# A change to a kernel

A Trainium2 kernel in raw Bass. Each change is traced through the code before it is run; then its result is given, and at the end why.

## The inputs

From the reference program:

~~~python
kernel_name = 'mk_hybrid_d1_jaxref_r8_8ed3bf'
~~~

The reference program's inputs, by name, type and shape:

~~~text
L0_attn_a_hidden_tokens: float32 [2, 2048, 128]
L0_attn_a_W_in: float32 [128, 644]
L0_attn_a_conv_w: float32 [384, 4]
L0_attn_a_conv_b: float32 [384]
L0_attn_a_dt_bias: float32 [4]
L0_attn_a_A_log: float32 [4]
L0_attn_a_D_param: float32 [4]
L0_attn_a_norm_w: float32 [256]
L0_attn_a_W_out: float32 [256, 128]
L0_attn_a_rms_w: float32 [128]
L0_attn_a_mlp_w1: float32 [128, 512]
L0_attn_a_mlp_b1: float32 [512]
L0_attn_a_mlp_w2: float32 [512, 128]
L0_attn_a_mlp_b2: float32 [128]
L0_attn_b_W1: float32 [64, 128]
L0_attn_b_b1: float32 [128]
L0_attn_b_W2: float32 [128, 128]
L0_attn_b_b2: float32 [128]
L0_ffn_weight: float32 [128, 128]
L0_ffn_bias: float32 [128]
~~~

## The kernel

This version passes the check below. Parts that the changes do not touch are left out, as marked.

~~~python
from contextlib import ExitStack
import numpy as np
import concourse.bass as bass
from concourse import mybir
F32 = mybir.dt.float32
I32 = mybir.dt.int32
ALU = mybir.AluOpType
ACT = mybir.ActivationFunctionType
AX_X = mybir.AxisListType.X
P = 128
B, T, D = 2, 2048, 128
C = T // P
S = T // P
# ... lines 14 to 26 left out
def run_steps(eng, count, body):
    body(0, 0)
    body(1, 1)
    with eng.Fori(1, count // 2 - 1) as pair:
# ... lines 31 to 38 left out
class Order:
    def __init__(self, eng, sem):
        self.eng, self.sem, self.value = eng, sem, 0
    def add(self, ins):
        ins.then_inc(self.sem, 1)
        self.value = self.value + 1
    def wait(self, but=0):
        self.eng.wait_ge(self.sem, self.value - but)
    def then(self, ins):
        self.add(ins)
        self.wait()
    def steps(self, count, body):
        start, per = self.value, [None]
        def one(i, u):
# ... lines 53 to 55 left out
            if isinstance(i, int):
                n = self.value - before
                if per[0] is None:
                    per[0] = n
                assert per[0] == n
        run_steps(self.eng, count, one)
        self.value = start + per[0] * count
def build(nc, x, w_in, conv_w, conv_b, dt_bias, a_log, d_param, norm_w, w_out, rms_w, mlp_w1, mlp_b1,
          mlp_w2, mlp_b2, f_w1, f_b1, f_w2, f_b2, q_w, q_b, masks, dft, idft, pos, out):
    ctx = ExitStack()
    with ctx:
# ... lines 67 to 97 left out
        Z = view(reg_zt, 0, "p (k r c) -> p k r c", k=S, r=2, c=B * D)
        TZ = view(reg_xt, 0, "p (k r c) -> p k r c", k=S, r=2, c=B * D)
# ... lines 100 to 122 left out
        XD4 = view(reg_xt, 4096, "p (u n) -> p u n", u=2, n=512)
        QV = view(reg_xt, 5120, "p (u n) -> p u n", u=2, n=512)
        QM = view(reg_xt, 6144, "p (u n) -> p u n", u=2, n=512)
        XQ = view(reg_xt, 7168, "p (u n) -> p u n", u=2, n=512)
# ... lines 127 to 175 left out
        flags = sb("flags", [P, 2])
        qs = sb("qs", [P, 2, 2, 16])
# ... lines 178 to 184 left out
        fs_ready, to_turn, turned = sem("fs_ready"), sem("to_turn"), sem("turned")
# ... lines 186 to 214 left out
        v_ready = [sem(f"v{n}_ready") for n in range(2)]
        q_ready = [sem(f"q{n}_ready") for n in range(2)]
        qt_psum = [sem(f"q{n}t_psum") for n in range(2)]
# ... lines 218 to 221 left out
        n3_ready, s1_psum, z_ready, fft_dve, fft_pool, s1i_psum, x3_ready = (
            sem(n) for n in ("n3_ready", "s1_psum", "z_ready", "fft_dve", "fft_pool", "s1i_psum", "x3_ready"))
# ... lines 224 to 226 left out
        def _(sp):
            def row(dst, src):
                return sp.dma_start(dst, src.rearrange("(o n) -> o n", o=1).broadcast_to((P, src.shape[0])))
            for dst, src in ((POS, pos), (FW1[:, :], f_w1), (FB1[:, :], f_b1.rearrange("(p o) -> p o", o=1)),
                             (FW2[:, :], f_w2)):
                sp.dma_start(dst, src).then_inc(ld_filter, 16)
# ... lines 233 to 241 left out
            sp.dma_start(G, dft.rearrange("p (s r k) -> p s r k", s=S, r=2)).then_inc(ld_g0, 16)
            row(ALB[:, :], a_log).then_inc(ld_params, 16)
            row(DPB[:, :], d_param).then_inc(ld_params, 16)
            sp.dma_start(NW[:, :], norm_w.rearrange("(m p) -> p m", p=P), allow_slow_non_contiguous=True).then_inc(ld_params, 16)
            sp.dma_start(WO[:, :, :], w_out.rearrange("(m p) n -> p m n", p=P)).then_inc(ld_params, 16)
            sp.dma_start(RW[:, :], rms_w.rearrange("(p o) -> p o", o=1)).then_inc(ld_params, 16)
            sp.dma_start(W1[:, :], mlp_w1).then_inc(ld_params, 16)
            sp.dma_start(B1[:, :], mlp_b1.rearrange("(m p) -> p m", p=P), allow_slow_non_contiguous=True).then_inc(ld_params, 16)
            sp.dma_start(W2[:, :, :], mlp_w2.rearrange("(m p) n -> p m n", p=P)).then_inc(ld_params, 16)
            row(B2[:, :], mlp_b2).then_inc(ld_params, 16)
            sp.dma_start(QW[:, :], q_w).then_inc(ld_params, 16)
            row(QB[:, :], q_b).then_inc(ld_params, 16)
            sp.wait_ge(ln1_ready, 1)
            for b in range(B):
                sp.dma_start(ln_dram[b].rearrange("c p n -> p c n"), LNN[:, :, b, :]).then_inc(ln_stored, 16)
            sp.wait_ge(ln_stored, 16 * B)
            for b in range(B):
                sp.dma_start(LNP[:, :, b, :],
                             ln_dram[b].rearrange("c p n -> (c p) n").rearrange("(p s) n -> p s n", s=S))\
                    .then_inc(ld_ln, 16)
            sp.wait_ge(fs_ready, 1)
            for b in range(B):
                sp.dma_start(XP[:, :, b, :], x[b].rearrange("(p s) d -> p s d", s=S)).then_inc(ld_xp, 16)
            for i in range(C):
                sp.wait_ge(mo_ready, i + 1)
                for b in range(B):
                    sp.dma_start(MP[i * (P // S):(i + 1) * (P // S), :, b, :],
                                 MO[:, i % 2, b, :]).then_inc(mo_stored[i % 2], 16)
            for b in range(B):
                sp.dma_start(X2[:, :, b, :], x[b].rearrange("(p s) d -> p s d", s=S)).then_inc(ld_x2, 16)
            for u in range(2):
                sp.wait_ge(mo_stored[u], 16 * B * C // 2)
            sp.dma_start(G, dft.rearrange("p (s r k) -> p s r k", s=S, r=2)).then_inc(ld_g, 16)
            sp.dma_start(GI, idft.rearrange("p (s r k) -> p s r k", s=S, r=2)).then_inc(ld_gi, 16)
            out_v = out.rearrange("b (p i s) d -> i b p s d", i=S // 2, s=2)
            def store_out(i, u):
                sp.wait_ge(ffn_done[1], i + 1)
                for b in range(B):
                    sp.dma_start(out_v[i, b, :, :, :],
                                 YO[:, u, :].rearrange("p (s b d) -> p s b d", s=2, b=B)[:, :, b, :])\
                        .then_inc(stored[u], 16)
# ... lines 283 to 301 stand in the diff
        TURNED = [(k, s0) for k in range(1, 4) for s0 in range(1, 4)]
# ... lines 303 to 311 stand in the diff
            else:
                for n, (k, s0) in enumerate(TURNED):
                    order.add(eng.tensor_scalar(tmp[:, n, :, c0:c1], z[:, 4 * k + s0, :, c0:c1],
                                                twiddle(k, s0, sg)[1], None, ALU.mult))
                order.wait()
                if not fused:
                    for k, s0 in TURNED:
                        a = z[:, 4 * k + s0, :, c0:c1]
                        order.add(eng.tensor_scalar(a, a, twiddle(k, s0, sg)[0], None, ALU.mult))
                    order.wait()
            for n, (k, s0) in enumerate(TURNED):
                cs = twiddle(k, s0, sg)[0]
                if helped:
                    eng.wait_ge(turned, before + n + 1)
                for r, op in ((0, ALU.add), (1, ALU.subtract)):
                    a, t = z[:, 4 * k + s0, r, c0:c1], tmp[:, n, 1 - r, c0:c1]
                    if fused:
                        order.add(eng.scalar_tensor_tensor(out=a, in0=a, scalar=cs, in1=t, op0=ALU.mult, op1=op))
                    else:
# ... lines 331 to 337 stand in the diff
            for b in range(B):
                lo, hi = max(c0, b * D), min(c1, (b + 1) * D)
                if lo < hi:
                    parts.append((slice(lo, hi), slice(lo - b * D, hi - b * D)))
            for c, f in parts:
                order.add(eng.tensor_tensor(tmp[:, :, 0, c], a[:, :, 1, c], FS[:, :, 1, f], ALU.mult))
                order.add(eng.tensor_tensor(tmp[:, :, 1, c], a[:, :, 0, c], FS[:, :, 1, f], ALU.mult))
            order.wait()
            for c, f in parts:
                for r in range(2):
                    order.add(eng.tensor_tensor(a[:, :, r, c], a[:, :, r, c], FS[:, :, 0, f], ALU.mult))
            order.wait()
            for c, f in parts:
                order.add(eng.tensor_tensor(dst[:, :, 0, c], a[:, :, 0, c], tmp[:, :, 0, c], ALU.subtract))
                order.add(eng.tensor_tensor(dst[:, :, 1, c], a[:, :, 1, c], tmp[:, :, 1, c], ALU.add))
            order.wait()
        X_SPLIT = B * D - POOL_COLS
        TILES = S // 2
        def stage_of(i, lag):
            return i - lag if 0 <= i - lag < TILES else None
        def rows4(i):
            return reg_xp[:, :].rearrange("p (i k d) -> p i k d", k=4, d=D)[:, i, :, :]
        def inverse_bank(s):
            return bank[s if s < S // 2 else 4 + s % 4]
        def blocks_of(a):
            return a.rearrange("p (n k) -> p n k", k=BLK)
        def wide_blocks(a):
            return a.unsqueeze(2).broadcast_to((P, a.shape[1], BLK))
        @block.gpsimd
        def _(pool):
            order = Order(pool, pool_order)
            def own_instruction():
                pool.wait_ge(consts_ready, 2)
            pool.memset(ONES[:, :], 1.0).then_inc(consts_ready, 1)
            pool.memset(HS[:, :, :], 0.0).then_inc(consts_ready, 1)
            pool.memset(UT[:, 0, :, 0:3], 0.0).then_inc(hist0_ready, 1)
            pool.wait_ge(zf_ready, S // 2)
            dft16(order, ZF, TF, FS, 1, (0, D), False)
            pool.memset(flags[:, 0:1], 0.0).then_inc(fs_ready, 1)
            pool.wait_ge(ld_proj, 16 * N_PROJ)
# ... lines 378 to 423 left out
                    stage(i + 2, u)
            run_steps(pool, C, scan)
            gate(C - 1, 1)
            def h_tail_step(i, u):
                own_instruction()
                pool.wait_ge(h_scaled, i + 1)
                pool.tensor_tensor(MP[:, i + S // 2, :, 0:D], MP[:, i + S // 2, :, 0:D], XP[:, i + S // 2, :, :],
                                   ALU.add).then_inc(h_tail, 1)
            run_steps(pool, S // 2, h_tail_step)
            pool.wait_ge(ld_x2, 16 * B)
            def mlp_residual(j):
                rt = RT[:, j % 2].rearrange("p (s b) d -> p s b d", b=B)
                if 2 * j < S // 2:
                    pool.wait_ge(h_rows, 2 * j + 2)
                else:
                    pool.wait_ge(h_tail, 2 * j + 2 - S // 2)
                if j >= 2:
                    pool.wait_ge(x1_ready, j - 1)
                order.then(pool.tensor_tensor(rt, X2[:, 2 * j:2 * j + 2], MP[:, 2 * j:2 * j + 2, :, 0:D], ALU.add))
                pool.tensor_tensor(RT[:, j % 2], RT[:, j % 2], B2[:, :].unsqueeze(1).broadcast_to((P, 4, D)),
                                   ALU.add).then_inc(rt_ready, 1)
            def quantised(j, n):
                u = j % 2
                pool.wait_ge(v_ready[n], j + 1)
                if j >= 2:
                    pool.wait_ge(qt_psum[n], j - 1)
                order.then(pool.tensor_tensor(QV[:, u, :], QV[:, u, :], QM[:, u, :], ALU.subtract))
                pool.tensor_tensor(blocks_of(XQ[:, u, :]), blocks_of(QV[:, u, :]), wide_blocks(qs[:, u, 0, :]),
                                   ALU.mult).then_inc(q_ready[n], 1)
            def ffn_residual(j, n):
                if j >= 2:
                    pool.wait_ge(ffn_done[n], j - 1)
                pool.tensor_tensor(RQ[:, j % 2, :].rearrange("p (k d) -> p k d", d=D), rows4(j),
                                   QB[:, :].unsqueeze(1).broadcast_to((P, 4, D)), ALU.add).then_inc(res_ready[n], 1)
            for i in range(TILES + 1):
                m, x, q = (stage_of(i, lag) for lag in (0, 1, 2))
                if m is not None:
                    mlp_residual(m)
                if q is not None:
                    quantised(q, 0)
# ... lines 464 to 479 stand in the diff
        def _(dve):
            order = Order(dve, dve_order)
            var_all, ST_all = var, ST
            def rsqrt(v, y, t=st_t[0], beside=lambda k: None):
                order.then(dve.tensor_scalar(t[:, :].bitcast(I32), v[:, :].bitcast(I32), 1, None,
                                             ALU.logical_shift_right))
                order.then(dve.tensor_scalar(y[:, :].bitcast(I32), t[:, :].bitcast(I32), -1.0,
                                             float(0x5f3759df), ALU.mult, ALU.add))
                for _ in range(3):
                    order.add(dve.tensor_tensor(t[:, :], y[:, :], y[:, :], ALU.mult))
                    beside(_)
                    order.wait()
                    order.then(dve.scalar_tensor_tensor(out=t[:, :], in0=t[:, :], scalar=-0.5, in1=v[:, :],
                                                        op0=ALU.mult, op1=ALU.mult))
                    order.then(dve.scalar_tensor_tensor(out=y[:, :], in0=t[:, :], scalar=1.5, in1=y[:, :],
                                                        op0=ALU.add, op1=ALU.mult))
            def moments(m, squares=False, cols=slice(0, 32)):
                a, b, c = (t[:, cols] for t in st_t)
                m, var, ST = m[:, cols], var_all[:, cols], ST_all[:, cols, :]
                order.add(dve.tensor_tensor(a[:, :], ST[:, :, 1], ST[:, :, 4], ALU.add))
                order.add(dve.tensor_tensor(b[:, :], ST[:, :, 1], ST[:, :, 4], ALU.subtract))
                order.then(dve.tensor_tensor(c[:, :], ST[:, :, 2], ST[:, :, 5], ALU.add))
                order.add(dve.tensor_scalar(m[:, :], a[:, :], 0.5, None, ALU.mult))
                order.add(dve.tensor_scalar(c[:, :], c[:, :], 1.0 / D, EPS, ALU.mult, ALU.add))
                order.then(dve.scalar_tensor_tensor(out=b[:, :], in0=b[:, :], scalar=0.25, in1=b[:, :],
                                                    op0=ALU.mult, op1=ALU.mult))
                order.then(dve.tensor_tensor(var[:, :], b[:, :], c[:, :], ALU.add))
                if squares:
                    order.then(dve.tensor_tensor(b[:, :], m[:, :], m[:, :], ALU.mult))
                    order.then(dve.tensor_tensor(var[:, :], var[:, :], b[:, :], ALU.add))
            def quantise(src, v, m, sc, inv, beside=lambda k: None):
                def then(k, ins):
                    order.add(ins)
                    done = order.value
                    beside(k)
                    dve.wait_ge(dve_order, done)
                then(0, dve.tensor_reduce(sc, blocks_of(src), AX_X, ALU.max, apply_absolute_value=True))
                then(1, dve.tensor_scalar(sc, sc, 1.0 / 7.5, 1e-30, ALU.mult, ALU.max))
                then(2, dve.reciprocal(inv, sc))
                then(3, dve.tensor_tensor(blocks_of(v), blocks_of(src), wide_blocks(inv), ALU.mult))
                then(4, dve.tensor_scalar(m.bitcast(I32), v.bitcast(I32), 0x7f800000, None, ALU.bitwise_and))
                then(5, dve.tensor_scalar(m, m, 1.0, 1.5 * 2.0 ** 20, ALU.max, ALU.mult))
                return dve.tensor_tensor(v, v, m, ALU.add)
# ... lines 523 to 532 left out
            order.wait()
            dve.wait_ge(ld_proj, 16 * N_PROJ)
            for k in range(TAPS):
                ins = dve.tensor_tensor(WC[:, k, :], WI[:, 2 * DIN:2 * DIN + 2 * NS], CWB[:, :, k], ALU.mult)
# ... lines 537 to 550 left out
            def conv(i, u):
# ... lines 552 to 560 left out
                for k in range(1, TAPS):
                    for m in range(2):
                        order.wait(1)
                        ins = dve.scalar_tensor_tensor(out=XC[:, u, m], in0=raw(m, k), scalar=CW[:, m, k:k + 1],
# ... lines 565 to 588 left out
            order.then(quantise(QW[:, :], SQ[:, 0, 0:P], SQ[:, 0, P:], qs[:, 0, 0, 0:NB], qs[:, 0, 1, 0:NB]))
            order.then(dve.tensor_tensor(SQ[:, 0, 0:P], SQ[:, 0, 0:P], SQ[:, 0, P:], ALU.subtract))
            dve.tensor_tensor(blocks_of(QW[:, :]), blocks_of(SQ[:, 0, 0:P]), wide_blocks(qs[:, 0, 0, 0:NB]),
                              ALU.mult).then_inc(wq_ready, 1)
            dve.wait_ge(dt_log, 1)
            order.then(dve.scalar_tensor_tensor(out=DT[:, :, :, :], in0=DTR[:, :, :, :], scalar=0.0,
# ... lines 595 to 605 left out
            def operands(i, u):
# ... lines 607 to 616 left out
                for b in range(B):
                    dve.wait_ge(exp_ready, 2 * i + b + 1)
                    ins = dve.tensor_tensor(MT[:, u, b], ES[:, u, b], GM[:, b, :].unsqueeze(1).broadcast_to((P, NH, P)),
                                            ALU.mult)
                ins.then_inc(operands_ready, 1)
            def results(i, u):
# ... lines 623 to 632 left out
                for b in range(B):
                    ins = dve.tensor_tensor(YN[:, u, b], bank[7 - 2 * b][:, 0:256].rearrange("p (h d) -> p h d", d=HD),
# ... lines 635 to 652 left out
            order.then(dve.tensor_scalar(var[:, :], MP[:, :, :, D:D + 1].rearrange("p s b o -> p (s b o)"),
                                         1.0 / DIN, EPS, ALU.mult, ALU.add))
            rsqrt(var, rgate)
            dve.memset(flags[:, 1:2], 0.0).then_inc(rgate_ready, 1)
# ... lines 657 to 661 left out
            def h_step(i, u):
                for b in range(B):
                    ins = dve.scalar_tensor_tensor(out=MP[:, i, b, 0:D], in0=MP[:, i, b, 0:D],
                                                   scalar=col(rgate, i, b), in1=XP[:, i, b, :],
                                                   op0=ALU.mult, op1=ALU.add)
                ins.then_inc(h_rows, 1)
                if reused(i, 1):
                    dve.wait_ge(h_rows, i)
                    row_stats(MP, i - 1)
            run_steps(dve, S // 2, h_step)
            dve.wait_ge(h_rows, S // 2)
            order.then(row_stats(MP, S // 2 - 1))
            moments(mean, squares=True, cols=slice(0, S))
            def tail_stats(s):
                dve.wait_ge(h_tail, s - S // 2 + 1)
                order.add(row_stats(MP, s))
            rsqrt(var[:, 0:S], rstd[:, 0:S], st_t[0][:, 0:S], lambda k: tail_stats(S // 2 + k))
            def hn(j, k):
                if k == 0 and j >= 2:
                    dve.wait_ge(hnt_psum, j - 1)
                ins = dve.tensor_scalar(HN[:, j % 2, k, :], MP[:, 2 * j + k // B, k % B, 0:D],
                                        rstd[:, 4 * j + k:4 * j + k + 1], None, ALU.mult)
                if k == 3:
                    ins.then_inc(hn_ready, 1)
            def mlp_out(j):
                dve.wait_ge(down_ready, j + 1)
                dve.wait_ge(rt_ready, j + 1)
                dve.tensor_tensor(rows4(j), bank[3][:, :].rearrange("p (k d) -> p k d", d=D), RT[:, j % 2], ALU.add)\
                    .then_inc(x1_ready, 1)
            def ffn_out(j):
                dve.wait_ge(ffn_psum[0], j + 1)
                dve.wait_ge(res_ready[0], j + 1)
                dve.tensor_tensor(rows4(j), bank[5][:, :].rearrange("p (k d) -> p k d", d=D),
                                  RQ[:, j % 2, :].rearrange("p (k d) -> p k d", d=D), ALU.add)\
                    .then_inc(ffn_done[0], 1)
            def row_moments(j, done, at, rows):
                dve.wait_ge(done, j + 1)
                for k in rows:
                    ins = dve.bn_stats(ST[:, at + k, :], rows4(j)[:, k, :])
                order.add(ins)
            def quant(j, n, beside=lambda k: None):
                u = j % 2
# ... lines 704 to 711 stand in the diff
            for s in range(S // 2 + 3, S):
                tail_stats(s)
            order.wait()
            moments(mean, squares=True, cols=slice(S, 2 * S))
            rsqrt(var[:, S:], rstd[:, S:], st_t[0][:, S:])
            for i in range(TILES + 3):
                nxt, x, q, f = (stage_of(i, lag) for lag in (-2, 1, 2, 3))
                def beside(k):
                    if x is not None:
                        if k == 0:
                            mlp_out(x)
                        if k in (1, 2):
                            row_moments(x, x1_ready, 0, (2 * k - 2, 2 * k - 1))
                    if f is not None:
                        if k == 3:
                            ffn_out(f)
                        if k in (4, 5):
                            row_moments(f, ffn_done[0], 4, (2 * k - 8, 2 * k - 7))
                if q is not None and q < TILES - 1:
                    quant(q, 0, beside)
                else:
                    for k in range(6):
                        beside(k)
                def hn_beside(k):
                    if nxt is not None:
                        hn(nxt, k)
                if x is None and f is None:
                    for k in range(4):
                        hn_beside(k)
                    continue
                order.wait()
                cols = slice(0 if x is not None else 4, 8 if f is not None else 4)
                nm, rs = rows_nmr[:, i % 2, cols], rows_rstd[:, i % 2, cols]
                moments(mean, cols=cols)
                rsqrt(var[:, cols], rs, st_t[0][:, cols], hn_beside)
                hn_beside(3)
                dve.scalar_tensor_tensor(out=nm, in0=mean[:, cols], scalar=-1.0, in1=rs, op0=ALU.mult, op1=ALU.mult)\
                    .then_inc(rows_ln, 1)
                dve.wait_ge(rows_ln, max(i, 1))
                if f is not None:
                    if f >= 2:
                        dve.wait_ge(s1_psum, 2 * f - 2)
                    for k in range(4):
# ... lines 755 to 769 stand in the diff
                                  XP[:, s, :, :], ALU.add).then_inc(x3_ready, 1)
            def x3_moments(s):
                dve.wait_ge(x3_ready, s + 1)
                for b in range(B):
                    ins = dve.bn_stats(ST[:, 2 * s + b, :], XP[:, s, b, :])
                order.add(ins)
            def factors(cols):
                order.wait()
                moments(mean, cols=cols)
                rsqrt(var[:, cols], rstd[:, cols], st_t[0][:, cols])
                dve.scalar_tensor_tensor(out=nmr[:, cols], in0=mean[:, cols], scalar=-1.0, in1=rstd[:, cols],
                                         op0=ALU.mult, op1=ALU.mult).then_inc(lnq_ready, 1)
            def finish(j):
                u = j % 2
                dve.wait_ge(ffn_psum[1], j + 1)
                dve.wait_ge(res_ready[1], j + 1)
                if j >= 2:
                    dve.wait_ge(stored[u], 8 * B * (j - u))
                dve.tensor_tensor(YO[:, u, :], bank[2 + u][:, :], RQ[:, u, :], ALU.add)\
                    .then_inc(ffn_done[1], 1)
            for s in range(S // 2):
                x3(s)
                if s >= 1:
                    x3_moments(s - 1)
            x3_moments(S // 2 - 1)
            factors(slice(0, S))
            for i in range(TILES + 2):
                q, f = stage_of(i, 0), stage_of(i, 2)
                def beside(k):
                    s = S // 2 + 4 * q + k
                    if k < 4:
                        x3(s)
                    if 1 <= k < 5:
                        x3_moments(s - 1)
                if i == 2:
                    factors(slice(S, 2 * S))
                if q is not None and q < 2:
                    quant(q, 1, beside)
                elif q is not None:
                    quant(q, 1, lambda k: finish(f) if k == 3 else None)
                else:
                    finish(f)
        @block.scalar
        def _(act):
# ... lines 814 to 944 left out
            def xhat(j, n, factors):
                if j >= 2:
                    act.wait_ge(v_ready[n], j - 1)
                for k in range(4):
                    nm, rs = factors(k)
                    ins = act.activation(XD4[:, j % 2, k * D:(k + 1) * D], rows4(j)[:, k, :], ACT.Identity,
                                         bias=nm, scale=rs)
                ins.then_inc(xhat_ready[n], 1)
            def take_q(j, n, src):
                act.wait_ge(qt_psum[n], j + 1)
                if j >= 2:
                    act.wait_ge(ffn_psum[n], j - 1)
                act.activation(XDT[:, j % 2, :], src[:, :], ACT.Copy).then_inc(qt_ready[n], 1)
            def take_z(s):
                act.wait_ge(s1_psum, s + 1)
                act.activation(Z[:, s, :, :].rearrange("p r c -> p (r c)"), bank[6 + s % 2][:, :], ACT.Copy)\
                    .then_inc(z_ready, 1)
            act.wait_ge(rgate_ready, 1)
            def h_scale(i, u):
                for b in range(B):
                    ins = act.activation(MP[:, i + S // 2, b, 0:D], MP[:, i + S // 2, b, 0:D], ACT.Copy,
                                         scale=rgate[:, :].rearrange("p (s b) -> p s b", b=B)[:, i + S // 2, b:b + 1])
                ins.then_inc(h_scaled, 1)
            run_steps(act, S // 2, h_scale)
            take_hnt(0)
            for i in range(TILES + 4):
                m, nxt, x, t, z = (stage_of(i, lag) for lag in (0, -1, 1, 2, 4))
                for f in range(FM):
                    if m is not None:
                        mlp_silu(m, f)
                    if z is not None and f < 2:
                        take_z(2 * z + f)
                if nxt is not None:
                    take_hnt(nxt)
                if x is not None:
                    act.wait_ge(rows_ln, i)
                    xhat(x, 0, lambda k: (rows_nmr[:, i % 2, k:k + 1], rows_rstd[:, i % 2, k:k + 1]))
                if t is not None and t < TILES - 1:
                    take_q(t, 0, bank[4])
                if x == TILES - 1:
                    take_q(x, 0, bank[4])
            c = slice(X_SPLIT, B * D)
            for n_turn, sg in enumerate((1, -1)):
                act.wait_ge(to_turn, n_turn + 1)
                for n, (k, s0) in enumerate(TURNED):
                    cs, sn = twiddle(k, s0, sg)
                    a = Z[:, 4 * k + s0, :, c]
                    act.activation(TZ[:, n, :, c], a, ACT.Copy, scale=sn)
                    act.activation(a, a, ACT.Copy, scale=cs).then_inc(turned, 1)
            for i in range(TILES + 2):
                x, t = stage_of(i, 0), stage_of(i, 2)
                if x is not None:
                    act.wait_ge(lnq_ready, 1 if x < TILES // 2 else 2)
                    xhat(x, 1, lambda k: (nmr[:, 4 * x + k:4 * x + k + 1], rstd[:, 4 * x + k:4 * x + k + 1]))
                if t is not None:
                    take_q(t, 1, bank[t % 2])
        @block.tensor
        def _(pe):
            pe.wait_ge(ld_filter, 16 * N_FILTER)
            for q in range(4):
                pe.matmul(bank[q][:, :], FW1[:, :], POS[:, q * 512:(q + 1) * 512], start=True, stop=True)\
                    .then_inc(f1_ready, 1)
            for q in range(4):
                pe.wait_ge(gelu_ready, q + 1)
                for s in range(4 * q, 4 * q + 4):
                    mm = pe.matmul(bank[4 + q][:, (s % 4) * D:(s % 4 + 1) * D], FHT[:, s * P:(s + 1) * P],
                                   FW2[:, :], start=True, stop=True)
                mm.then_inc(f2_ready, 1)
            pe.wait_ge(ld_g0, 16)
            for q in range(S // 2):
                pe.wait_ge(filt_ready, q // 2 + 1)
                if q >= 4:
                    pe.wait_ge(zf_ready, q - 3)
                for s in (2 * q, 2 * q + 1):
                    for r in range(2):
                        o = (s % 2) * 256 + r * P
                        mm = pe.matmul(bank[q % 4][:, o:o + P], G[:, s, r, :], FILT[:, s, :], start=True, stop=True)
                mm.then_inc(f3_ready, 1)
            pe.wait_ge(ld_proj, 16 * N_PROJ)
            pe.wait_ge(weights_ready, 1)
            pe.wait_ge(zf_ready, S // 2)
            def turn(i, u):
                pe.wait_ge(un_ready, i + 1)
                if reused(i, 1):
                    pe.wait_ge(ut_ready, i)
                for b in range(B):
                    mm = pe.transpose(bank[7][:, b * P:(b + 1) * P], UN[:, u, b, :], IDENT)
                mm.then_inc(unt_ready, 1)
            def project(i, u):
                pe.wait_ge(ut_ready, i + 1)
                if reused(i, 1):
                    pe.wait_ge(z_silu, i)
# ... lines 1037 to 1156 left out
            pe.wait_ge(intra_read, C)
            pe.transpose(bank[7][:, 256:384], QW[:, :], IDENT).then_inc(wqt_ready, 1)
            pe.wait_ge(wdt_ready, 1)
            def hn_turn(j):
                pe.wait_ge(hn_ready, j + 1)
                if j >= 1:
                    pe.wait_ge(hnt_ready, j)
                for k in range(4):
                    mm = pe.transpose(bank[0][:, k * P:(k + 1) * P], HN[:, j % 2, k, :], IDENT)
                mm.then_inc(hnt_psum, 1)
            def up(j):
                pe.wait_ge(hnt_ready, j + 1)
                for f in range(FM):
                    if FM * j + f >= 2:
                        pe.wait_ge(h1_ready, FM * j + f - 1)
                    pe.matmul(bank[1 + f % 2][:, :], W1[:, f * P:(f + 1) * P],
                              HNT[:, :, :].rearrange("p k n -> p (k n)"), start=True, stop=True)\
                        .then_inc(up_ready, 1)
            def down(j):
                pe.wait_ge(h1_ready, FM * (j + 1))
                if j >= 1:
                    pe.wait_ge(x1_ready, j)
                for k in range(4):
                    for f in range(FM):
                        mm = pe.matmul(bank[3][:, k * D:(k + 1) * D], H1T[:, f, k * P:(k + 1) * P], W2[:, f, :],
                                       start=(f == 0), stop=(f == FM - 1))
                mm.then_inc(down_ready, 1)
            def q_turn(j, n, dst, before):
                pe.wait_ge(q_ready[n], j + 1)
                if before > 0:
                    pe.wait_ge(qt_ready[n], before)
                for k in range(4):
                    mm = pe.transpose(dst[:, k * P:(k + 1) * P], XQ[:, j % 2, k * D:(k + 1) * D], IDENT)
                mm.then_inc(qt_psum[n], 1)
            def product(j, n, dst, before):
                pe.wait_ge(qt_ready[n], j + 1)
                if before > 0:
                    pe.wait_ge(ffn_done[n], before)
                for k in range(4):
                    mm = pe.matmul(dst[:, k * D:(k + 1) * D], XDT[:, j % 2, k * P:(k + 1) * P], WDT[:, :],
# ... lines 1197 to 1203 stand in the diff
                    mm = pe.matmul(bank[6 + s % 2][:, r * 256:(r + 1) * 256], G[:, s, r, :], N3[:, s // 2 % 2, s % 2, :],
                                   start=True, stop=True)
                mm.then_inc(s1_psum, 1)
            hn_turn(0)
            pe.wait_ge(ld_g, 16)
            for i in range(TILES + 3):
                m, nxt, q, z = (stage_of(i, lag) for lag in (0, -1, 2, 3))
                if m is not None:
                    up(m)
                if nxt is not None:
                    hn_turn(nxt)
                if m is not None:
                    down(m)
                if q is not None and q < TILES - 1:
                    q_turn(q, 0, bank[4], q)
                if z is not None:
                    first_stage(2 * z)
                    first_stage(2 * z + 1)
                if q is not None and q < TILES - 1:
                    product(q, 0, bank[5], q)
                if i == TILES:
# ... lines 1225 to 1233 stand in the diff
                    mm = pe.matmul(inverse_bank(s)[:, 0:256], GI[:, s, r, :], Z[:, s, r, :], start=(r == 0), stop=(r == 1))
                mm.then_inc(s1i_psum, 1)
            for s in range(S):
                last_stage(s)
            for j in range(TILES):
                q_turn(j, 1, bank[j % 2], j - 1)
                product(j, 1, bank[2 + j % 2], j - 1)
def constants():
    i = np.arange(P)
    masks = np.concatenate([np.eye(P), i[:, None] <= i[None, :], i[:, None] > i[None, :]], axis=1)
    k = i + 0.25
    s = np.arange(S)
    ang = 2 * np.pi * (k[None, None, :] * i[:, None, None] / P + k[None, None, :] * s[None, :, None] / T)
    fwd = np.stack([np.cos(ang), -np.sin(ang)], axis=2)
    inv = np.stack([np.cos(ang), -np.sin(ang)], axis=2).transpose(3, 1, 2, 0) / T
    t = np.arange(T, dtype=np.float32)[:, None]
    div = np.exp(np.arange(0, FQ, 2, dtype=np.float32) * np.float32(-np.log(np.float32(10000.0)) / FQ))
    a = (t * div.astype(np.float32)).astype(np.float32)
    pe = np.zeros((T, FQ))
    pe[:, 0::2], pe[:, 1::2] = np.sin(a.astype(np.float64)), np.cos(a.astype(np.float64))
    pos = pe.reshape(P, S, FQ).transpose(2, 1, 0).reshape(FQ, T)
    f = lambda z: np.ascontiguousarray(z, dtype=np.float32)
    return {"masks": f(masks), "dft": f(fwd.reshape(P, -1)), "idft": f(inv.reshape(P, -1)), "pos": f(pos)}
_INS = ['L0_attn_a_hidden_tokens', 'L0_attn_a_W_in', 'L0_attn_a_conv_w', 'L0_attn_a_conv_b', 'L0_attn_a_dt_bias',
        'L0_attn_a_A_log', 'L0_attn_a_D_param', 'L0_attn_a_norm_w', 'L0_attn_a_W_out', 'L0_attn_a_rms_w',
        'L0_attn_a_mlp_w1', 'L0_attn_a_mlp_b1', 'L0_attn_a_mlp_w2', 'L0_attn_a_mlp_b2', 'L0_attn_b_W1',
        'L0_attn_b_b1', 'L0_attn_b_W2', 'L0_attn_b_b2', 'L0_ffn_weight', 'L0_ffn_bias']
def kernel(**inputs):
    import numpy as _np
    import concourse.bacc as _bacc
    from concourse import mybir as _mybir
    from concourse.bass_utils import run_bass_kernel_spmd as _run
    nc = _bacc.Bacc("TRN2", target_bir_lowering=False, num_devices=1)
    arrays, args = {}, []
    named = [(n, _np.ascontiguousarray(inputs[n])) for n in _INS] + list(constants().items())
    for name, a in named:
        arrays[f"in_{name}_dram"] = a
        args.append(nc.dram_tensor(f"in_{name}_dram", a.shape, _mybir.dt.from_np(a.dtype), kind="ExternalInput").ap())
    args.append(nc.dram_tensor("out_0_dram", (B, T, D), F32, kind="ExternalOutput").ap())
    build(nc, *args)
    r = _run(nc, [arrays], core_ids=[0])
    return r.results[0]["out_0_dram"]
~~~

## The check

Each version is built for the chip and then run in the instruction-level simulator with its race detector on. The run must end, and the outputs must be finite and agree with the reference within bounds. A version can fail by a data race, a semaphore race, a deadlock, NaN or inf, wrong values, a read of memory that it has not written, or a refusal by the build. The simulator fills memory that was never written with NaN and refuses most reads of bytes that still belong to an earlier tile. The race detector takes semaphore waits and drains, with what follows from them, as order. Queue order serves between TensorE's matmuls and transposes, except in the row-tile case below; on another engine it does not order a compute instruction's write after an earlier compute instruction's read, whatever the distance. It also counts as data races, when nothing orders them, two engines on one PSUM bank and 32-partition quadrant, reads included; two matmuls from different row tiles of one tiling mode into one bank and quadrant; and two Pool instructions in which different Q7 cores both read or both write the same 16 partitions, the cores being counted from each operand's start partition. A wait on an engine's compute instruction covers its earlier compute instructions. Most reads of SBUF or PSUM bytes last written under another tensor's name are refused, padding included.

## Change 1, to the kernel above

~~~diff
--- before.py
+++ after.py
@@ -283,19 +283,28 @@
             run_steps(sp, S // 2, store_out)
             for u in range(2):
                 sp.wait_ge(stored[u], 16 * B * S // 4)
-        def butterflies(order, ins4, tmp, dst, sg, cols):
+        def butterflies(order, ins4, tmp, dst, sg, cols, arrived=None, block_done=None):
             eng, (c0, c1) = order.eng, cols
             t = [tmp[:, 4 * j:4 * j + 4, :, c0:c1] for j in range(4)]
             d = [dst[:, 4 * j:4 * j + 4, :, c0:c1] for j in range(4)]
-            for j in range(2):
-                order.add(eng.tensor_tensor(t[j], ins4[j], ins4[j + 2], ALU.add))
-                order.add(eng.tensor_tensor(t[2 + j], ins4[j], ins4[j + 2], ALU.subtract))
+            for j, part in ((0, slice(0, 4)), (1, slice(0, 4))) if arrived is None else (
+                    (0, slice(0, 4)), (1, slice(0, 2)), (1, slice(2, 4))):
+                if arrived is not None:
+                    arrived(S // 2 + 4 * j + part.stop)
+                order.add(eng.tensor_tensor(t[j][:, part], ins4[j][:, part], ins4[j + 2][:, part], ALU.add))
+                order.add(eng.tensor_tensor(t[2 + j][:, part], ins4[j][:, part], ins4[j + 2][:, part], ALU.subtract))
             order.wait()
+            up, down = (ALU.add, ALU.subtract) if sg > 0 else (ALU.subtract, ALU.add)
             order.add(eng.tensor_tensor(d[0], t[0], t[1], ALU.add))
+            order.add(eng.tensor_tensor(d[1][:, :, 0], t[2][:, :, 0], t[3][:, :, 1], up))
+            if block_done is not None:
+                order.wait(1)
+                block_done()
+            order.add(eng.tensor_tensor(d[1][:, :, 1], t[2][:, :, 1], t[3][:, :, 0], down))
             order.add(eng.tensor_tensor(d[2], t[0], t[1], ALU.subtract))
-            up, down = (ALU.add, ALU.subtract) if sg > 0 else (ALU.subtract, ALU.add)
-            order.add(eng.tensor_tensor(d[1][:, :, 0], t[2][:, :, 0], t[3][:, :, 1], up))
-            order.add(eng.tensor_tensor(d[1][:, :, 1], t[2][:, :, 1], t[3][:, :, 0], down))
+            if block_done is not None:
+                order.wait(1)
+                block_done()
             order.add(eng.tensor_tensor(d[3][:, :, 0], t[2][:, :, 0], t[3][:, :, 1], down))
             order.add(eng.tensor_tensor(d[3][:, :, 1], t[2][:, :, 1], t[3][:, :, 0], up))
             order.wait()
@@ -303,9 +312,9 @@
         def twiddle(k, s0, sg):
             ang = 2 * np.pi * k * s0 / 16
             return float(np.cos(ang)), sg * float(np.sin(ang))
-        def dft16(order, z, tmp, dst, sg, cols, fused, helped=None):
+        def dft16(order, z, tmp, dst, sg, cols, fused, helped=None, arrived=None, block_done=None):
             eng, (c0, c1) = order.eng, cols
-            butterflies(order, [z[:, 4 * j:4 * j + 4, :, c0:c1] for j in range(4)], tmp, z, sg, cols)
+            butterflies(order, [z[:, 4 * j:4 * j + 4, :, c0:c1] for j in range(4)], tmp, z, sg, cols, arrived)
             if helped:
                 to_turn, turned, before = helped
                 eng.memset(flags[:, 0:1], 0.0).then_inc(to_turn, 1)
@@ -331,7 +340,8 @@
                         order.add(eng.tensor_tensor(a, a, t, op))
             order.wait()
             z4 = z.rearrange("p (k s) r c -> p k s r c", s=4)
-            butterflies(order, [z4[:, :, j, :, c0:c1] for j in range(4)], tmp, dst, sg, cols)
+            butterflies(order, [z4[:, :, j, :, c0:c1] for j in range(4)], tmp, dst, sg, cols,
+                        block_done=block_done)
         def multiply(order, a, tmp, dst, cols):
             eng, (c0, c1) = order.eng, cols
             parts = []
@@ -464,16 +474,17 @@
                 if x is not None:
                     pool.wait_ge(x1_ready, x + 1)
                     ffn_residual(x, 0)
-                if x == TILES - 1:
-                    quantised(x, 0)
-            pool.wait_ge(z_ready, S)
+            pool.wait_ge(qt_psum[0], TILES)
             cols = (X_SPLIT, B * D)
-            dft16(order, Z, TZ, Z, 1, cols, False, (to_turn, turned, 0))
+            dft16(order, Z, TZ, Z, 1, cols, False, (to_turn, turned, 0), lambda n: pool.wait_ge(z_ready, n))
             multiply(order, Z, TZ, Z, cols)
-            dft16(order, Z, TZ, Z, -1, cols, False, (to_turn, turned, len(TURNED)))
-            pool.memset(flags[:, 0:1], 0.0).then_inc(fft_pool, 1)
+            def block_done():
+                pool.memset(flags[:, 0:1], 0.0).then_inc(fft_pool, 1)
+            dft16(order, Z, TZ, Z, -1, cols, False, (to_turn, turned, len(TURNED)), block_done=block_done)
+            block_done()
             for j in range(TILES):
-                quantised(j, 1)
+                if j < TILES - 1:
+                    quantised(j, 1)
                 pool.wait_ge(x3_ready, 2 * j + 2)
                 ffn_residual(j, 1)
         @block.vector
@@ -704,8 +715,15 @@
                 dve.wait_ge(xhat_ready[n], j + 1)
                 if j >= 2:
                     dve.wait_ge(q_ready[n], j - 1)
-                quantise(XD4[:, u, :], QV[:, u, :], QM[:, u, :], qs[:, u, 0, :], qs[:, u, 1, :], beside)\
-                    .then_inc(v_ready[n], 1)
+                v = quantise(XD4[:, u, :], QV[:, u, :], QM[:, u, :], qs[:, u, 0, :], qs[:, u, 1, :], beside)
+                if j < TILES - 1:
+                    v.then_inc(v_ready[n], 1)
+                    return
+                order.then(v)
+                dve.wait_ge(qt_psum[n], j - 1)
+                order.then(dve.tensor_tensor(QV[:, u, :], QV[:, u, :], QM[:, u, :], ALU.subtract))
+                dve.tensor_tensor(blocks_of(XQ[:, u, :]), blocks_of(QV[:, u, :]), wide_blocks(qs[:, u, 0, :]),
+                                  ALU.mult).then_inc(q_ready[n], 1)
             for j in range(2):
                 for k in range(4):
                     hn(j, k)
@@ -755,15 +773,17 @@
                         ins = dve.tensor_scalar(N3[:, f % 2].rearrange("p s (b d) -> p (s b) d", b=B)[:, k, :],
                                                 rows4(f)[:, k, :], rows_rstd[:, i % 2, 4 + k:5 + k],
                                                 rows_nmr[:, i % 2, 4 + k:5 + k], ALU.mult, ALU.add)
-                    ins.then_inc(n3_ready, 1)
+                        if k % B == B - 1:
+                            ins.then_inc(n3_ready, 1)
                 if x == TILES - 1:
                     quant(x, 0)
-            dve.wait_ge(z_ready, S)
             cols = (0, X_SPLIT)
-            dft16(order, Z, TZ, Z, 1, cols, True)
+            dft16(order, Z, TZ, Z, 1, cols, True, arrived=lambda n: dve.wait_ge(z_ready, n))
             multiply(order, Z, TZ, Z, cols)
-            dft16(order, Z, TZ, Z, -1, cols, True)
-            dve.memset(flags[:, 1:2], 0.0).then_inc(fft_dve, 1)
+            def block_done():
+                dve.memset(flags[:, 1:2], 0.0).then_inc(fft_dve, 1)
+            dft16(order, Z, TZ, Z, -1, cols, True, block_done=block_done)
+            block_done()
             def x3(s):
                 dve.wait_ge(s1i_psum, s + 1)
                 dve.tensor_tensor(XP[:, s, :, :], inverse_bank(s)[:, 0:256].rearrange("p (b d) -> p b d", b=B),
@@ -1197,7 +1217,7 @@
                                    start=True, stop=True)
                 mm.then_inc(ffn_psum[n], 1)
             def first_stage(s):
-                pe.wait_ge(n3_ready, s // 2 + 1)
+                pe.wait_ge(n3_ready, s + 1)
                 if s >= 2:
                     pe.wait_ge(z_ready, s - 1)
                 for r in range(2):
@@ -1225,9 +1245,10 @@
                     q_turn(i - 1, 0, bank[4], i - 1)
                     product(i - 1, 0, bank[5], i - 1)
             pe.wait_ge(ld_gi, 16)
-            pe.wait_ge(fft_dve, 1)
-            pe.wait_ge(fft_pool, 1)
             def last_stage(s):
+                if s in (0, S // 4, S // 2):
+                    pe.wait_ge(fft_dve, min(4 * s // S, 2) + 1)
+                    pe.wait_ge(fft_pool, min(4 * s // S, 2) + 1)
                 if s >= S // 2:
                     pe.wait_ge(x3_ready, s - 3)
                 for r in range(2):
~~~

### Trace

1. The hunks in order.
- `butterflies`: gains `arrived` and `block_done`, splits its first add/subtract, and reorders the `d[...]` writes in Z.
- `dft16`: passes both hooks on.
- Pool: `quantised(7, 0)` and `quantised(7, 1)` go. `z_ready >= S` becomes `qt_psum[0] >= TILES` plus staged `z_ready` waits. `fft_pool` now reaches 3.
- DVE `quant`: for j = 7 it does the subtract and the XQ write itself, and increments `q_ready[n]`.
- DVE tail: `n3_ready` is incremented twice per tile, `z_ready` is staged, and `fft_dve` reaches 3.
- PE: `first_stage` waits `n3_ready >= s + 1`. `last_stage` waits for the fft semaphores at s = 0, 4 and 8.

2. Staged arrival. Here S = 16 and TILES = 8. For j = 0 the butterfly reads Z rows 0-3 and 8-11 after `arrived(12)`. For j = 1 it reads rows 4, 5, 12, 13 after 14, and rows 6, 7, 14, 15 after 16. `take_z(s)` makes the count s + 1 in order, so each read has its rows.

3. Does early writing of TZ hit the quantiser's views? TZ covers `reg_xt`, 512 words per row: XD4 is rows 8-9, QV 10-11, QM 12-13, XQ 14-15. Pool waits `qt_psum[0] >= 8`, which follows `q_turn(7, 0)` and so DVE's last use. DVE writes rows 8-11 at `z_ready` 12. That needs `first_stage(11)` in PE trip 8, issued after `q_turn(6, 0)`, which is meant to follow Pool's `quantised(6, 0)`. Rows 14-15 wait for 16, in PE trip 10, after `q_turn(7, 0)` in trip 8. This closes provided the `q_ready` count means what it says.

4. `n3_ready`: the view is `"p s (b d) -> p (s b) d"`, so k = 1 ends s = 0 and k = 3 ends s = 1. Tile f leaves 2f + 1, then 2f + 2. `first_stage(s)` waiting for s + 1 matches at s = 0, 7 and 15. N3 reuse still waits `s1_psum >= 2 * f - 2`.

5. Output blocks. `order.wait(1)` before the first `block_done` leaves only `d[1][:, :, 0]` pending, so d[0] (rows 0-3) is complete. Before the second, only d[2] is pending, so rows 4-7 are complete. The third follows the final `order.wait()`. PE asks for 1 at s = 0, 2 at s = 4 and 3 at s = 8. The Z rows read are right.

6. Banks used early. `last_stage(0..7)` writes banks 0-7 once both fft counts reach 1, then 2. Banks 3 and 5 were read by DVE before its transform. Banks 6 and 7 were emptied by ACT before `z_ready` reached 16. Bank 4 was emptied before `product(7, 0)`, and banks 0-2 before the last `up`/`down` waits. No bank conflict appears.

7. Operands of the new DVE ending: `QV - QM`, then `blocks_of(XQ)` from QV and `qs`, all SBUF, the form Pool used. `qt_psum[n] >= 6` means `q_turn(5)` has read XQ slot 1, so slot reuse is safe. `order.then(v)` separates the add from the subtract.

8. Who now increments `q_ready[0]`? Pool gives seven (j = 0..6) and DVE one (j = 7). PE `q_turn(6, 0)` waits `q_ready[0] >= 7`. Can DVE's increment arrive before Pool's seventh? DVE trip 8 runs `quant(6, 0, beside)`, raising `v_ready[0]` to 7, then later `quant(7, 0)`. Its waits are `xhat_ready[0] >= 8`, `q_ready[0] >= 6` and `qt_psum[0] >= 6`. The last two reach only j = 5.

9. Do other waits imply `quantised(6, 0)`? ACT `xhat(7, 0)` in trip 8 comes before `take_q(6, 0, ...)`. Ahead of it stands `take_z(9)`, which needs `first_stage(9)`, in PE trip 7, where only `q_turn(5)` has run. DVE's `ffn_out(5)` needs `product(5)`, also trip 7. `s1_psum >= 8` needs trip 6. `mlp_out(7)` needs `rt_ready` 8, from Pool trip 7, before `quantised(6, 0)` in Pool trip 8. Nothing orders them. With Pool late, the counter goes 6 to 7 by DVE, PE's wait for 7 passes, and XQ slot 0 may hold tile 4. So a wait can be met by either of two unordered increments.

10. The same for n = 1: `quant(7, 1)` waits `q_ready[1] >= 6` and `qt_psum[1] >= 6`, and `finish(5)` needs only `product(5, 1)`, Pool's `ffn_residual(5, 1)` and earlier stores. Pool's `quantised(6, 1)` is again unordered with it.

11. The removed full fft wait had a second job. ACT `xhat(0, 1)` writes XD4 slot 0, TZ row 8, after `lnq_ready >= 1`. DVE's `factors(slice(0, S))` follows `x3(7)`, that is `s1i_psum >= 8`, that is `last_stage(7)`, which now needs only `fft_pool >= 2`. Pool then still has the `d[3]` operations to do, reading t[2] (TZ rows 8-11) in columns `X_SPLIT` to 255. ACT's `turned` work ends before that, and `xhat` with j < 2 waits for no `v_ready`. So ACT's write and Pool's read of row 8 are unordered: a data race, later in the program. DVE's own `d[3]` reads are complete before `factors`, and its QV write in `quant(0, 1)` comes after `x3(8)`, hence after count 3.

12. Deadlock: PE `q_turn(7, 0)` in trip 8 needs DVE's trip 8, whose waits stop at PE trip 7 and ACT's `xhat(7, 0)`. No cycle shows.

13. Two faults stand. The shared `q_ready[0]` counter is met first, at the end of the first quantised product. The XD4/TZ overlap comes after the inverse transform. Both are missing orders rather than certain wrong numbers, since Pool's two operations probably finish before DVE's longer sequence. The forecast is a semaphore race on `q_ready`, with the ACT/Pool data race as the next candidate.

Verdict before the run: it fails with a semaphore race (chance of passing: 5 in 100).

### Result

The version failed with a semaphore race.

~~~text
SemaphoreRace: DVE (I-2223) increments semaphore 196:q0_ready from 7 to 8 and is not ordered after PE (I-4665)'s wait for it >= 7, which can be met by Pool (I-568) (incremented it to 7) and also by this update: on hardware the wait may pass after either.
~~~

## Trying a fix

Steps 8 to 10 found this: PE's wait for `q0_ready` >= 7 can be met by Pool's seventh update or DVE's, reported from 7 to 8. DVE must first wait for count `j`, for both n. Step 11's `XD4` overlap needs ACT to wait for `fft_pool` 3.

~~~diff
--- before.py
+++ after.py
@@ -722,4 +722,5 @@
                 order.then(v)
                 dve.wait_ge(qt_psum[n], j - 1)
+                dve.wait_ge(q_ready[n], j)
                 order.then(dve.tensor_tensor(QV[:, u, :], QV[:, u, :], QM[:, u, :], ALU.subtract))
                 dve.tensor_tensor(blocks_of(XQ[:, u, :]), blocks_of(QV[:, u, :]), wide_blocks(qs[:, u, 0, :]),
@@ -1012,4 +1013,5 @@
                     act.activation(TZ[:, n, :, c], a, ACT.Copy, scale=sn)
                     act.activation(a, a, ACT.Copy, scale=cs).then_inc(turned, 1)
+            act.wait_ge(fft_pool, 3)
             for i in range(TILES + 2):
                 x, t = stage_of(i, 0), stage_of(i, 2)
~~~

DVE's eighth increment now follows Pool's seventh, so it is ordered after the updates PE's wait counts. Pool's seventh needs only `v_ready` 7 and older work, so no cycle appears. ACT writes `XD4` only after Pool's last `d[3]` read, and Pool's third count needs only finished `turned` work. The remaining risk is a buffer in the left-out part of `reg_xt` that the staged transform now overwrites early. Chance of passing: 80 in 100.

The patched version passed the check.

The run confirms that both waits together pass; neither was tested alone, and the patched version was not run on a chip. The `q_ready[n]` wait cures the fault and covers n = 1. It gives up DVE's last subtract and XQ write overlapping Pool's seventh quantisation. The `fft_pool` wait gives up ACT's early XD4 writes. Raising the `qt_psum[n]` wait to `j` is another place to mend: it would order DVE's increment after PE's wait for `j`. The forecast's overwritten buffer guessed at left-out lines; the check reported none.

## Why change 1 failed

For a wait for at least a count, a further increment is safe when ordered after the wait, or after the increments that the wait counted. The patch supplies the second order. Before the change all eight increments came from Pool, in turn.

A chip could be harmed (not run). The Trainium skill's architecture page says engines run in parallel and synchronize only through semaphores. If DVE came first, PE could transpose XQ slot 0 with tile 4 in it or half overwritten.

The wait for `fft_pool` serves a different rule: a write must be ordered after another engine's earlier read of the same bytes. No run shows that fault alone.

The trace in hindsight. The forecast before the first run was right. Steps 8 and 9 decided it: the unordered increment and PE's wait for 7 match the message, and the waits of 6 stand in the code. Step 3 closed only "provided the `q_ready` count means what it says", which step 8 then showed it need not. Step 10's twin on `q_ready[1]` is removed by the same line of `quant`. The second fault of step 11 is not in the patched version, but no result confirms or refutes it on its own, since the failing run stopped earlier. Step 13's remark that Pool "probably" finishes first is a guess about timing (not run).

To carry over. When one tile's share of a counted semaphore moves to another engine, check that the new engine's increment is ordered, directly or through other waits, either after the increments up to the previous count or after the consumer's wait for that count. An order after the count before that one is not enough.
